# A change to a kernel

A Trainium2 kernel in Tile for eight cores. Each change is traced through the code before it is run; then its result is given, and at the end why.

## The inputs

From the reference program:

~~~python
kernel_name = 'mk_xattn_ffn_d1_seqx_r4_4e5ba6'
~~~

The reference program's inputs, by name, type and shape, before any split over the cores:

~~~text
x: bfloat16 [8, 112, 256]
ctx_768: bfloat16 [8, 375, 192]
L0_xattn_Wq: bfloat16 [256, 256]
L0_xattn_bq: bfloat16 [256]
L0_xattn_Wk: bfloat16 [192, 256]
L0_xattn_bk: bfloat16 [256]
L0_xattn_Wv: bfloat16 [192, 256]
L0_xattn_bv: bfloat16 [256]
L0_xattn_Wo: bfloat16 [256, 256]
L0_xattn_bo: bfloat16 [256]
L0_ffn_W_exp: bfloat16 [256, 1024]
L0_ffn_b_exp: bfloat16 [1024]
L0_ffn_up_weights: bfloat16 [10, 512, 2, 2]
L0_ffn_up_bias: bfloat16 [1024]
L0_ffn_down_weights: bfloat16 [10, 512, 2, 2]
L0_ffn_W_con: bfloat16 [1024, 256]
L0_ffn_b_con: bfloat16 [256]
L0_ffn_down_bias: bfloat16 [256]
~~~

## The kernel

This version passes the check below.

~~~python
import numpy as np
import ml_dtypes
import concourse.bass as bass
from concourse import masks, mybir
BF = mybir.dt.bfloat16
F32 = mybir.dt.float32
ALU = mybir.AluOpType
ACTF = mybir.ActivationFunctionType
T, D, S, CK, H, DH = 112, 256, 375, 192, 16, 16
KP, NCH = 125, 3
I32 = mybir.dt.int32
ET = mybir.EngineType
LENG = [ET.PE, ET.Activation, ET.DVE]
ENGS = {ET.PE, ET.Activation, ET.DVE, ET.Pool, ET.SP}
ALLC = ("core_a", "core_b", "hbm")
def input_shard_spec():
    return {
        "x": (ALLC, None, None),
        "ctx_768": (ALLC, None, None),
        "L0_ffn_W_exp": (None, ALLC),
        "L0_ffn_b_exp": (ALLC,),
        "L0_ffn_up_bias": (ALLC,),
    }
def _block_consts():
    c = np.zeros((128, 7 * 128 + 127), np.float32)
    b, r = np.arange(128)[:, None] // 64, np.arange(128)[:, None] % 64
    i = np.arange(128)[None, :]
    for s in range(7):
        c[:, 128 * s : 128 * s + 128] = ((i >> (s + 1)) == (r >> s)) & (((i >> s) & 1) == b)
        n = 1 << s
        c[:, 896 + n - 1 : 896 + 2 * n - 1] = (r % n) == np.arange(n)[None, :]
    return c.astype(ml_dtypes.bfloat16)
def _sel_consts():
    c = np.zeros((8, 24, 4, 28), np.float32)
    for core in range(8):
        k0, k1, k2 = core & 1, (core >> 1) & 1, core >> 2
        for i0 in range(2):
            c[core, 8 + 2 * k1 + k0, 2 * k2 + i0, i0] = 1
            c[core, 12 + 2 * k2 + k1, 2 * i0 + k0, 14 + i0] = 1
            for i1 in range(2):
                c[core, 4 + 2 * i0 + k0, 2 * k1 + i1, 2 + 2 * i1 + i0] = 1
                c[core, 12 + 4 + 2 * k2 + i0, 2 * i1 + k1, 14 + 2 + 2 * i1 + i0] = 1
                for i2 in range(2):
                    c[core, 2 * i0 + i1, 2 * k0 + i2, 6 + 4 * i2 + 2 * i1 + i0] = 1
                    c[core, 12 + 8 + 2 * i1 + i0, 2 * i2 + k2, 14 + 6 + 4 * i2 + 2 * i1 + i0] = 1
    return c.reshape(8 * 24, 112).astype(ml_dtypes.bfloat16)
SAFE = 72.0
PIECES = ((0, 16), (16, 48), (48, 80), (80, 112))
QUARTER = float(0x3E800000)
def kernel(tc, ins, outs):
    nc = tc.nc
    out = outs[0]
    V, A, G, PE, SP = nc.vector, nc.scalar, nc.gpsimd, nc.tensor, nc.sync
    consts = _block_consts()
    ctab = nc.inline_tensor(np.ascontiguousarray(consts[:, 0:896]), name="ctab")
    dtab = nc.inline_tensor(np.ascontiguousarray(consts[:, 896:]), name="dtab")
    stab = nc.inline_tensor(_sel_consts(), name="stab")
    with (
        tc.sbuf_pool(name="sb", bufs=1) as sb,
        tc.psum_pool(name="ps", bufs=2) as psS,
        tc.psum_pool(name="po", bufs=1) as psO,
        tc.psum_pool(name="pm", bufs=2) as psM,
        tc.psum_pool(name="pf", bufs=1) as psF,
    ):
        def pm(shape, dt=F32):
            return psM.tile(shape, dt, name="pm")
        def pf(shape, dt=F32):
            return psF.tile(shape, dt, name="pf")
        def psc_tile(p=128):
            return psS.tile([p, 2, 512], F32, name="psc")
        def st(shape, dt, name):
            return sb.tile(shape, dt, name=name)
        x_sb = st([T + 1, D], BF, "x_sb")
        ctx_sb = st([KP, NCH, CK], BF, "ctx_sb")
        cst = st([128, 896], BF, "cst")
        dlt = st([128, 127], BF, "dlt")
        sel = st([24, 112], BF, "sel")
        wq = st([128, 2, D], BF, "wq")
        wk = st([96, 2, D], BF, "wk")
        wv = st([96, 2, D], BF, "wv")
        wo4 = st([128, 4, D], BF, "wo4")
        ones = st([KP, 32], BF, "ones")
        bcol = [st([128, 2], BF, f"bcol{i}") for i in range(2)]
        b32 = [st([128, 2], F32, f"b32{i}") for i in range(2)]
        bvb = st([KP, D], BF, "bvb")
        bxb = st([T, 2, D], BF, "bxb")
        bcd = st([T, D], F32, "bcd")
        x1c = st([T, D], F32, "x1c")
        wex = st([128, 2, 128], BF, "wex")
        wexT = st([128, 257], BF, "wexT")
        wco = st([128, 8, D], BF, "wco")
        upb = st([128, 1], BF, "upb")
        upf = st([128, 1], F32, "upf")
        ubc = st([128, 1], F32, "ubc")
        ubj = st([128, 8], F32, "ubj")
        callr = st([128, 8], F32, "callr")
        w789r = st([24, 512], BF, "w789r")
        wrow = st([14, 256], BF, "wrow")
        idt = st([128, 128], BF, "idt")
        hmask = st([128, 4], BF, "hmask")
        vaug = st([KP, NCH, H, 32], BF, "vaug")
        zer = st([128, 512], BF, "zer")
        dummy = st([1, 2], F32, "dummy")
        epst = st([T, 1], F32, "epst")
        hm8 = st([128, 8], BF, "hm8")
        hmf = st([128, 4], F32, "hmf")
        qs0 = st([128, T], BF, "qs0")
        qs1 = st([128, T], BF, "qs1")
        absb = st([128, 2], BF, "absb")
        kmax = [st([128, 1], F32, f"kmax{i}") for i in range(2)]
        qmax = [st([128, 1], BF, f"qmax{i}") for i in range(2)]
        absk = st([128, 1], F32, "absk")
        hmb = st([128, 8], BF, "hmb")
        hk = [st([128, 8], BF, f"hk{i}") for i in range(2)]
        bmax = [st([KP, 1], F32, f"bmax{i}") for i in range(2)]
        shf = st([KP, 1], F32, "shf")
        scl = st([1, 2], I32, "scl")
        sreg = [A.alloc_register(f"sreg{i}") for i in range(2)]
        idb = st([T + 1, T], BF, "idb")
        flag = st([1, 1], I32, "flag")
        ident = idt[:]
        ws = (ins["L0_ffn_up_weights"], ins["L0_ffn_down_weights"])
        g_s = st([128, 257], BF, "g_s")
        g_r = st([128, 8, 257], BF, "g_r")
        u_s = st([128, 257], BF, "u_s")
        u_r = st([128, 8, 257], BF, "u_r")
        d_s = st([128, D], BF, "d_s")
        d_r = st([128, 8, D], BF, "d_r")
        y_s = st([T, D], BF, "y_s")
        y_r = st([T, 8, D], BF, "y_r")
        kT = [st([128, KP * NCH], BF, f"kT{i}") for i in range(2)]
        qb = st([128, 2, 4, T], BF, "qb")
        ctxT = st([96, 2, KP * NCH], BF, "ctxT")
        xnT = st([128, 2, T], BF, "xnT")
        lden = [st([128, 2, T], F32, f"lden{i}") for i in range(2)]
        rden = [st([128, 2, T], F32, f"rden{i}") for i in range(2)]
        attnT = st([128, 4, T], BF, "attnT")
        xn2T = st([128, 2, T], BF, "xn2T")
        gT = st([128, 8, T], BF, "gT")
        def col(i):
            return ins[i].rearrange("(k p) -> p k", k=2)
        def lnorm(src, name, after_stats=None):
            sta = st([T, 6], F32, name + "st")
            mv = st([T, 2], F32, name + "mv")
            sd = st([T, 1], F32, name + "sd")
            rs = st([T, 1], F32, name + "rs")
            o = st([T, D], BF, name + "o")
            V.bn_stats(out=sta[:], in_=src)
            V.bn_aggr(out=mv[:], in_=sta[:])
            A.activation(sd[:], mv[:, 1:2], ACTF.Ln, bias=epst[:])
            A.activation(rs[:], sd[:], ACTF.Exp, scale=-0.5)
            if after_stats:
                after_stats()
            V.tensor_scalar(out=o[:], in0=src, scalar1=mv[:, 0:1], scalar2=rs[:], op0=ALU.subtract, op1=ALU.mult)
            return o
        cctx = tc.collective(
            replica_groups=[list(range(8))],
            shared_outs=[g_r[:], u_r[:], d_r[:], y_r[:]],
            sems=3 + len(PIECES),
        )
        with tc.manual_schedule(engines=ENGS), cctx as cc:
            def rowb(n, p):
                return ins[n].rearrange("(o n) -> o n", o=1).to_broadcast([p, D])
            V.memset(zer[:], 0.0)
            V.memset(wo4[:], 0.0)
            A.dma_start(out=x_sb[0:T], in_=ins["x"][0])
            SP.dma_start(out=ctx_sb[:], in_=ins["ctx_768"][0].rearrange("(p c) d -> p c d", c=NCH))
            A.dma_start(out=wk[:], in_=ins["L0_xattn_Wk"].rearrange("(k p) n -> p k n", k=2))
            A.dma_start(out=wq[:], in_=ins["L0_xattn_Wq"].rearrange("(k p) n -> p k n", k=2))
            masks.make_identity(nc, idt[:])
            G.dma_start(out=bcol[1][:], in_=col("L0_xattn_bk"))
            G.dma_start(out=bcol[0][:], in_=col("L0_xattn_bq"))
            G.memset(idb[96 : T + 1], 1.0)
            G.tensor_copy(idb[0:T], ident[0:T, 0:T])
            pid = SP.partition_id()
            for m in range(2):
                SP.dma_start(out=wrow[7 * m : 7 * m + 7, :], in_=ws[m][0:7, bass.ds(pid * 64, 64)].rearrange("s r a b -> s (r a b)"))
            SP.dma_start(out=dlt[:], in_=dtab[:, :])
            SP.dma_start(out=cst[:], in_=ctab[:, :])
            SP.dma_start(out=wv[:], in_=ins["L0_xattn_Wv"].rearrange("(k p) n -> p k n", k=2))
            for m in range(2):
                SP.dma_start(out=w789r[12 * m : 12 * m + 12, :], in_=ws[m][7:10].rearrange("s (q p) a b -> (s q) (p a b)", q=4))
            SP.dma_start(out=sel[:], in_=stab[bass.ds(pid * 24, 24), :])
            SP.dma_start(out=bvb[:], in_=rowb("L0_xattn_bv", KP))
            SP.dma_start(out=wex[:], in_=ins["L0_ffn_W_exp"].rearrange("(k p) n -> p k n", k=2))
            SP.dma_start(out=wexT[:, 256:257], in_=ins["L0_ffn_b_exp"].rearrange("(p o) -> p o", o=1))
            SP.dma_start(out=wco[:], in_=ins["L0_ffn_W_con"].rearrange("(g p) c -> p g c", g=8))
            for j in range(4):
                SP.dma_start(
                    out=wo4[32 * j : 32 * j + 16],
                    in_=ins["L0_xattn_Wo"].rearrange("(g j d) n -> j d g n", g=4, j=4)[j],
                )
            SP.dma_start(out=x_sb[T : T + 1], in_=ins["L0_xattn_bo"].rearrange("(o n) -> o n", o=1))
            SP.dma_start(out=upb[:], in_=ins["L0_ffn_up_bias"].rearrange("(p o) -> p o", o=1))
            for i, n in enumerate(("L0_ffn_b_con", "L0_ffn_down_bias")):
                SP.dma_start(out=bxb[:, i], in_=rowb(n, T))
            V.memset(dummy[:], 1.0)
            V.memset(vaug[:, :, :, 16:32], 0.0)
            V.memset(ones[:], 1.0)
            V.memset(epst[:], 1e-5)
            def fill(n, out, w=64):
                for i in range(n):
                    PE.matmul(out[:, w * (i % 4) : w * (i % 4) + w], zer[:, 0 : out.shape[0]], zer[:, 0:w], start=True, stop=True)
            A.add_instruction(mybir.InstLoadActFuncSet(name=nc.get_next_instruction_name(), engine=ET.Activation, act_func_set_id=6))
            V.tensor_reduce(out=hmask[:], in_=idt[:].rearrange("p (s h e) -> p h s e", s=2, h=4), axis=mybir.AxisListType.XY, op=ALU.max)
            V.tensor_reduce(out=hm8[:], in_=idt[:].rearrange("p (h e) -> p h e", e=16), axis=mybir.AxisListType.X, op=ALU.max)
            V.tensor_single_scalar(out=hm8[:], in_=hm8[:], scalar=-0.25, op=ALU.mult)
            def ctx_t():
                pcs = [pm([96, NCH, 128], BF), pf([96, NCH, 128], BF)]
                for k in range(2):
                    for c in range(NCH):
                        PE.transpose(pcs[k][:, c, 0:KP], ctx_sb[:, c, 96 * k : 96 * k + 96], ident[:KP, :KP])
                ctv = ctxT[:].rearrange("p k (c n) -> p k c n", c=NCH)
                return ctv, pcs
            def kproj(g, pk, k):
                PE.matmul(pk, wk[:, k, 128 * g : 128 * g + 128], ctxT[:, k], start=(k == 0), stop=(k == 1))
            def kevac(g, pk):
                V.tensor_scalar(out=kT[g][:], in0=pk, scalar1=b32[1][:, g : g + 1], scalar2=None, op0=ALU.add)
            def qproj(g, pq):
                for k in range(2):
                    PE.matmul(pq, wq[:, k, 128 * g : 128 * g + 128], xnT[:, k], start=(k == 0), stop=(k == 1))
            def qmask0():
                for h in (2, 3):
                    A.activation(qb[:, 0, h], qs0[:], ACTF.Identity, scale=hmf[:, h : h + 1])
                G.tensor_tensor(out=qb[:, 0, 1], in0=qs0[:], in1=hmask[:, 1:2].to_broadcast([128, T]), op=ALU.mult)
                V.tensor_scalar(out=qb[:, 0, 0], in0=qs0[:], scalar1=hmf[:, 0:1], scalar2=None, op0=ALU.mult)
            def kbound(i):
                V.tensor_reduce(out=kmax[i][:], in_=kT[0][:] if i == 0 else pk1, axis=mybir.AxisListType.X, op=ALU.max, apply_absolute_value=True)
            def khead(i):
                if i == 1:
                    V.scalar_tensor_tensor(out=hk[1][:], in0=hm8[:], scalar=kmax[1][:], in1=hmb[:], op0=ALU.mult, op1=ALU.add)
                    return
                V.tensor_scalar(out=hk[i][:], in0=hm8[:], scalar1=kmax[i][:], scalar2=None, op0=ALU.mult)
            def qbound(g, pq):
                V.tensor_reduce(out=qmax[g][:], in_=pq[:], axis=mybir.AxisListType.X, op=ALU.max, apply_absolute_value=True)
            def bound(g, pb):
                PE.matmul(pb, qmax[g][:].to_broadcast([128, KP]), hk[g][:], start=True, stop=False)
                PE.matmul(pb, absb[:, g : g + 1].to_broadcast([128, KP]), hk[g][:], start=False, stop=True)
            def least(i, pb):
                V.tensor_reduce(out=bmax[i][:], in_=pb, axis=mybir.AxisListType.X, op=ALU.min)
            def shift():
                V.tensor_scalar(out=shf[:], in0=bmax[0][:], scalar1=SAFE, scalar2=0.0, op0=ALU.add, op1=ALU.min)
            def scale(i):
                V.tensor_scalar(out=scl[:, i : i + 1], in0=bmax[i][0:1, :], scalar1=-SAFE, scalar2=QUARTER, op0=ALU.is_ge, op1=ALU.mult)
            def vproj(c, pv):
                for k in range(2):
                    PE.matmul(pv, ctxT[:, k, KP * c : KP * c + KP], wv[:, k], start=(k == 0), stop=(k == 1))
            def vevac(c, n, pv):
                V.tensor_tensor(
                    out=vaug[:, c : c + n, :, 0:16],
                    in0=pv.rearrange("p c (h d) -> p c h d", h=H),
                    in1=bvb[:].rearrange("p (h d) -> p h d", h=H).unsqueeze(1).to_broadcast([KP, n, H, DH]),
                    op=ALU.add,
                )
            pe, ps = {}, {}
            def scores(g, c):
                psc = psc_tile(KP)
                for q in range(2):
                    PE.matmul(
                        psc[:, q, 0:448],
                        kT[g][64 * q : 64 * q + 64, KP * c : KP * c + KP],
                        qb[64 * q : 64 * q + 64, g],
                        start=True,
                        stop=True,
                    )
                ps[g, c] = psc
            def exps(g, c):
                psc = ps[g, c]
                pexp = st([KP, 8, T], BF, f"pexp{g}{c}")
                src, dst = psc[:, :, 0:448], pexp[:].rearrange("p (q h) t -> p q (h t)", q=2)
                if g == 0 and c == 0:
                    A.activation(dst, src, ACTF.Exp, bias=shf[:], scale=0.25)
                else:
                    A.activation(dst, src, ACTF.Exp, scale=sreg[g])
                pe[g, c] = pexp
            def pvmm(g, c, po):
                for q in range(2):
                    for j in range(4):
                        PE.matmul(
                            po[32 * j : 32 * j + 32, 0, q],
                            vaug[:, c, 8 * g + 4 * q + j],
                            pe[g, c][:, 4 * q + j],
                            start=(c == 0 and q == 0),
                            stop=False,
                        )
                for j in range(4):
                    PE.matmul(
                        po[32 * j : 32 * j + 32, 1],
                        ones[:],
                        pe[g, c][:].rearrange("p (q j) t -> p j q t", q=2)[:, j],
                        start=False,
                        stop=(c == 2),
                    )
            def log_den(g):
                A.activation(lden[g][:], po[g][:, 1], ACTF.Ln)
            def inv_den(g):
                A.activation(rden[g][:], lden[g][:], ACTF.Exp, scale=-1.0)
            def norm(g):
                V.tensor_tensor(out=attnT[:, 2 * g : 2 * g + 2], in0=po[g][:, 0], in1=rden[g][:], op=ALU.mult)
            wsel = st([128, 2, 2, 7], BF, "wsel")
            wexp = st([128, 508], BF, "wexp")
            c78 = st([128, 2, 2, 2], F32, "c78")
            call = st([128, 2, 2, 4], F32, "call")
            c7s = st([128, 2, 14], F32, "c7s")
            dc = st([128, 2, 8, 128], BF, "dc")
            ta = st([128, 2, 64], F32, "ta")
            tb = st([128, 2, 64], F32, "tb")
            mfull = st([128, 2, 128], BF, "mfull")
            mdT = st([128, 128], BF, "mdT")
            def pick():
                pw = pf([128, 2, 14])
                for a in range(2):
                    for b in range(2):
                        PE.matmul(
                            pw[64 * b : 64 * b + 64, a],
                            wrow[:].rearrange("s (r e) -> s r e", e=4)[:, :, 2 * a + b],
                            idt[0:14, 0:14],
                            start=(a == 0),
                            stop=(a == 1),
                        )
                V.tensor_copy(wsel[:].rearrange("p a m s -> p a (m s)"), pw[:])
            def expand(lo, hi):
                for s in range(lo, hi):
                    n = 1 << s
                    G.tensor_tensor(
                        out=wexp[:, 4 * n - 4 : 8 * n - 4].rearrange("p (m a q) -> p m a q", m=2, a=2),
                        in0=wsel[:, :, :, s].rearrange("p a m -> p m a").unsqueeze(3).to_broadcast([128, 2, 2, n]),
                        in1=dlt[:, n - 1 : 2 * n - 1].unsqueeze(1).unsqueeze(1).to_broadcast([128, 2, 2, n]),
                        op=ALU.mult,
                    )
            def compose_mm():
                pfs = pf([128, 508])
                for s in range(7):
                    n = 1 << s
                    seg = slice(4 * n - 4, 8 * n - 4)
                    PE.matmul(pfs[:, seg], cst[:, 128 * s : 128 * s + 128], wexp[:, seg], start=(s == 0), stop=(s == 6))
                return pfs
            def compose(pfs, between):
                V.tensor_copy(ta[:, :, 0:2], pfs[:, 0:4].rearrange("p (m a) -> p m a", m=2))
                cur, nxt = ta, tb
                for s in range(1, 6):
                    if s in between:
                        between[s]()
                    n = 1 << s
                    V.tensor_tensor(
                        out=nxt[:, :, 0 : 2 * n].rearrange("p m (a q) -> p m a q", a=2),
                        in0=cur[:, :, 0:n].unsqueeze(2).to_broadcast([128, 2, 2, n]),
                        in1=pfs[:, 4 * n - 4 : 8 * n - 4].rearrange("p (m a q) -> p m a q", m=2, a=2),
                        op=ALU.mult,
                    )
                    cur, nxt = nxt, cur
                return cur
            def compose_last(pfs, cur, m):
                V.tensor_tensor(
                    out=mfull[:, m].rearrange("p (a q) -> p a q", a=2),
                    in0=cur[:, m].unsqueeze(1).to_broadcast([128, 2, 64]),
                    in1=pfs[:, 252:508].rearrange("p (m a q) -> p m a q", m=2, a=2)[:, m],
                    op=ALU.mult,
                )
            def cross_mm():
                pcs = pf([128, 28])
                for e in range(4):
                    PE.matmul(pcs[:], w789r[:].rearrange("r (p e) -> r p e", e=4)[:, :, e], sel[:, 28 * e : 28 * e + 28], start=(e == 0), stop=(e == 3))
                return pcs
            def cross_evac(pcs):
                V.tensor_copy(c7s[:], pcs[:].rearrange("p (m v) -> p m v", m=2))
            def cross():
                G.tensor_tensor(
                    out=c78[:],
                    in0=c7s[:, :, 2:6].rearrange("p m (a g) -> p m a g", a=2),
                    in1=c7s[:, :, 0:2].unsqueeze(2).to_broadcast([128, 2, 2, 2]),
                    op=ALU.mult,
                )
                G.tensor_tensor(
                    out=call[:],
                    in0=c7s[:, :, 6:14].rearrange("p m (a g) -> p m a g", a=2),
                    in1=c78[:].rearrange("p m a g -> p m (a g)").unsqueeze(2).to_broadcast([128, 2, 2, 4]),
                    op=ALU.mult,
                )
            def diags():
                G.tensor_tensor(
                    out=dc[:, 0],
                    in0=ident.unsqueeze(1).to_broadcast([128, 8, 128]),
                    in1=call[:].rearrange("p m a g -> p m (a g)")[:, 0].unsqueeze(2).to_broadcast([128, 8, 128]),
                    op=ALU.mult,
                )
            def down(lo, hi):
                for g in range(lo, hi):
                    V.tensor_scalar(out=dc[:, 1, g], in0=mdT[:], scalar1=call[:].rearrange("p m a g -> p m (a g)")[:, 1, g : g + 1], scalar2=None, op0=ALU.mult)
            def wex_t0():
                pw = pm([128, 2, 128], BF)
                for k in range(2):
                    PE.transpose(pw[:, k], wex[:, k], ident)
                return pw
            def wex_t1(pw):
                V.tensor_copy(wexT[:, 0:256].rearrange("p (k n) -> p k n", k=2), pw[:])
            def gmap():
                pg = pm([128, 257])
                PE.matmul(pg[:], mfull[:, 0], wexT[:], start=True, stop=True)
                return pg
            def ei(b):
                return 4 * (b & 1) + 2 * ((b >> 1) & 1) + (b >> 2)
            psc0, psc1 = psc_tile(), psc_tile()
            fill(10, psc0[:, 0], 128)
            fill(20, psc0[:, 0])
            ctv, pcs = ctx_t()
            fill(6, psc0[:, 1])
            G.tensor_copy(hmf[:], hmask[:])
            G.tensor_copy(b32[1][:], bcol[1][:])
            G.tensor_copy(b32[0][:], bcol[0][:])
            xn = lnorm(x_sb[0:T], "ln1", lambda: [V.tensor_copy(ctv[:, k], pcs[k][:, :, 0:KP]) for k in range(2)])
            pk = pm([128, KP * NCH])
            px = pm([128, 2, T], BF)
            kproj(0, pk[:], 0)
            kproj(0, pk[:], 1)
            for k in range(2):
                PE.transpose(px[:, k], xn[:, 128 * k : 128 * k + 128], ident[:T, :T])
            V.tensor_copy(xnT[:], px[:])
            A.activation(kT[0][:], pk[:], ACTF.Identity, bias=b32[1][:, 0:1])
            pk1 = psc1[:, 0, 0 : KP * NCH]
            pq = [psc1[:, 1, 0:T], pm([128, T])]
            pick()
            V.scalar_tensor_tensor(out=absk[:], in0=b32[1][:, 1:2], scalar=-1.0, in1=b32[1][:, 1:2], op0=ALU.mult, op1=ALU.max)
            V.tensor_scalar(out=hmb[:], in0=hm8[:], scalar1=absk[:], scalar2=None, op0=ALU.mult)
            fill(6, psc0[:, 1])
            expand(0, 3)
            qproj(0, pq[0])
            fill(20, psc0[:, 1])
            kbound(0)
            V.scalar_tensor_tensor(out=absb[:], in0=b32[0][:], scalar=-1.0, in1=b32[0][:], op0=ALU.mult, op1=ALU.max)
            A.activation(qs0[:], pq[0], ACTF.Identity, bias=b32[0][:, 0:1])
            khead(0)
            qbound(0, qs0)
            qmask0()
            expand(3, 7)
            kproj(1, pk1, 0)
            kproj(1, pk1, 1)
            qproj(1, pq[1][:])
            kbound(1)
            A.activation(qs1[:], pq[1][:], ACTF.Identity, bias=b32[0][:, 1:2])
            A.activation(kT[1][:], pk1, ACTF.Identity, bias=b32[1][:, 1:2])
            fill(8, psc0[:, 1])
            pb0 = pm([KP, 8])
            bound(0, pb0[:])
            pb = psO.tile([KP, 2, D], F32, name="po")
            least(0, pb0[:])
            shift()
            scale(0)
            scores(0, 0)
            px7 = cross_mm()
            exps(0, 0)
            A.reg_load(sreg[0], scl[:, 0:1])
            vproj(0, pb[:, 0])
            scores(0, 1)
            exps(0, 1)
            cross_evac(px7)
            qbound(1, qs1)
            khead(1)
            vevac(0, 1, pb[:, 0:1])
            G.tensor_tensor(out=qb[:, 1], in0=qs1[:].unsqueeze(1).to_broadcast([128, 4, T]), in1=hmask[:].unsqueeze(2).to_broadcast([128, 4, T]), op=ALU.mult)
            cross()
            diags()
            pfs = compose_mm()
            pw = wex_t0()
            pb2 = pm([KP, 8])
            bound(1, pb2[:])
            scores(0, 2)
            exps(0, 2)
            vproj(1, pb[:, 1])
            pv2 = pm([KP, D])
            def unsafe_flag():
                V.tensor_scalar(out=flag[:], in0=bmax[0][0:1, :], scalar1=bmax[1][0:1, :], scalar2=-SAFE, op0=ALU.min, op1=ALU.is_lt)
            cur = compose(pfs, {2: lambda: least(1, pb2[:]), 3: lambda: scale(1), 4: unsafe_flag, 5: lambda: wex_t1(pw)})
            A.reg_load(sreg[1], scl[:, 1:2])
            vproj(2, pv2[:])
            scores(1, 0)
            exps(1, 0)
            compose_last(pfs, cur, 0)
            compose_last(pfs, cur, 1)
            vevac(1, 1, pb[:, 1:2])
            unsafe = nc.values_load(flag[0:1, 0:1], engines=LENG, min_val=0, max_val=1)
            scores(1, 1)
            exps(1, 1)
            pg = gmap()
            po = [psO.tile([128, 2, 2, T], F32, name="po"), pm([128, 2, 2, T])]
            pmt = pf([128, 128], BF)
            PE.transpose(pmt[:], mfull[:, 1], ident)
            V.tensor_copy(g_s[:], pg[:])
            V.tensor_copy(mdT[:], pmt[:])
            vevac(2, 1, pv2[:].unsqueeze(1))
            n = cc.remote_dma_broadcast_einops(g_r[:], g_s[:], remote_sem=cc.sems[0], repeat="R p f -> S p R f")
            scores(1, 2)
            exps(1, 2)
            pvmm(0, 0, po[0])
            pvmm(0, 1, po[0])
            pvmm(0, 2, po[0])
            pvmm(1, 0, po[1])
            with tc.If(unsafe > 0):
                sc = st([T, S], F32, "sc")
                mx = st([T, 1], F32, "mx")
                pr = st([T, S], BF, "pr")
                for h in range(H):
                    q, j = h // 4 % 2, h % 4
                    ps1 = psS.tile([T, S], F32, name="psc")[:]
                    PE.matmul(ps1, qb[64 * q : 64 * q + 64, h // 8, j], kT[h // 8][64 * q : 64 * q + 64], start=True, stop=True)
                    V.tensor_scalar(out=sc[:], in0=ps1, scalar1=0.25, scalar2=1e4, op0=ALU.mult, op1=ALU.min)
                    V.tensor_single_scalar(out=sc[:], in_=sc[:], scalar=-1e4, op=ALU.max)
                    V.tensor_reduce(out=mx[:], in_=sc[:], axis=mybir.AxisListType.X, op=ALU.max)
                    V.tensor_scalar(out=sc[:], in0=sc[:], scalar1=mx[:], scalar2=None, op0=ALU.subtract)
                    A.activation(pr[:], sc[:], ACTF.Exp)
                    pt1 = psS.tile([KP, NCH, 128], BF, name="psc")
                    for c in range(NCH):
                        PE.transpose(pt1[:, c, 0:T], pr[:, KP * c : KP * c + KP], ident[:T, :T])
                    for c in range(NCH):
                        V.tensor_copy(pe[h // 8, c][:, h % 8], pt1[:, c, 0:T])
                for c in range(NCH):
                    pvmm(0, c, po[0])
                pvmm(1, 0, po[1])
            pvmm(1, 1, po[1])
            down(0, 8)
            G.tensor_copy(upf[:], upb[:])
            G.tensor_copy(
                callr[:].rearrange("p (z y x) -> p z y x", z=2, y=2),
                call[:].rearrange("p m a g -> p m (a g)")[:, 0].rearrange("p (x y z) -> p z y x", x=2, y=2),
            )
            G.tensor_tensor(out=bcd[:], in0=bxb[:, 0], in1=bxb[:, 1], op=ALU.add)
            pvmm(1, 2, po[1])
            log_den(0)
            log_den(1)
            inv_den(0)
            inv_den(1)
            pX = psc_tile()[:, 0, 0:D]
            def xmm(lo, hi):
                for g in range(lo, hi):
                    PE.matmul(pX, dc[:, 1, g], wco[:, g], start=(g == 0), stop=(g == 7))
            px1 = pm([T, D])[:]
            PE.matmul(px1, idb[:], x_sb[:], start=True, stop=False)
            pus = pf([128, 256])
            cc.wait_inc(cc.sems[0], n, acquire=[g_r[:]])
            def usum(k):
                for r in range(8):
                    PE.matmul(pus[:, 128 * k : 128 * k + 128], g_r[:, r, 128 * k : 128 * k + 128], dc[:, 0, ei(r)], start=(r == 0 and k == 0), stop=(r == 7 and k == 1))
            V.tensor_tensor_reduce(
                out=ubj[:],
                in0=g_r[:, :, 256],
                in1=callr[:],
                scale=1.0,
                scalar=upf[:],
                op0=ALU.mult,
                op1=ALU.add,
                accum_out=ubc[:],
            )
            V.tensor_copy(u_s[:, 256:257], ubc[:])
            norm(0)
            norm(1)
            usum(0)
            usum(1)
            A.copy(u_s[:, 0:256], pus[:])
            n1 = cc.remote_dma_broadcast_einops(u_r[:], u_s[:], remote_sem=cc.sems[1], repeat="R p f -> S p R f")
            xmm(0, 1)
            for b in range(4):
                PE.matmul(px1, attnT[:, b], wo4[:, b], start=False, stop=(b == 3))
            xmm(1, 8)
            sta = st([T, 6], F32, "ln2st")
            mv = st([T, 2], F32, "ln2mv")
            sd = st([T, 1], F32, "ln2sd")
            rs = st([T, 1], F32, "ln2rs")
            xc = st([T, D], BF, "ln2xc")
            dg = st([T, T], BF, "ln2dg")
            V.bn_stats(out=sta[:], in_=px1)
            V.bn_aggr(out=mv[:], in_=sta[:])
            A.activation(sd[:], mv[:, 1:2], ACTF.Ln, bias=epst[:])
            A.copy(d_s[:], pX)
            A.activation(rs[:], sd[:], ACTF.Exp, scale=-0.5)
            V.tensor_scalar(out=xc[:], in0=px1, scalar1=mv[:, 0:1], scalar2=None, op0=ALU.subtract)
            V.tensor_scalar(out=dg[:], in0=ident[0:T, 0:T], scalar1=rs[:], scalar2=None, op0=ALU.mult)
            n3 = cc.remote_dma_broadcast_einops(d_r[:], d_s[:], remote_sem=cc.sems[2], repeat="R p f -> S p R f")
            A.activation(dummy[:, 1:2], epst[0:1, :], ACTF.Gelu)
            px2 = pm([128, 2, T])
            for k in range(2):
                PE.matmul(px2[:, k], xc[:, 128 * k : 128 * k + 128], dg[:], start=(k == 0), stop=(k == 1))
            V.tensor_copy(xn2T[:], px2[:])
            V.tensor_tensor(out=x1c[:], in0=px1, in1=bcd[:], op=ALU.add)
            cc.wait_inc(cc.sems[1], n1, acquire=[u_r[:]])
            cc.wait_inc(cc.sems[2], n3, acquire=[d_r[:]])
            chunks = ((0, 3, psc_tile()[:, 0]), (3, 6, psc_tile()[:, 0]), (6, 8, pf([128, 2 * T])))
            def hbias(lo, hi, ph):
                PE.matmul(ph[:, 0 : T * (hi - lo)], ident, u_r[:, lo:hi, 256:257].to_broadcast([128, hi - lo, T]), start=True, stop=False)
            hbias(*chunks[0])
            hbias(*chunks[1])
            py = psO.tile([T, 512], F32, name="po")
            for i, (lo, hi, ph) in enumerate(chunks):
                if i == 2:
                    hbias(lo, hi, ph)
                for g in range(lo, hi):
                    for k in range(2):
                        PE.matmul(ph[:, T * (g - lo) : T * (g - lo) + T], u_r[:, g, 128 * k : 128 * k + 128], xn2T[:, k], start=False, stop=(g == hi - 1 and k == 1))
                A.activation(gT[:, lo:hi].rearrange("p g t -> p (g t)"), ph[:, 0 : T * (hi - lo)], ACTF.Gelu)
            py = py[:, 0:D]
            for g in range(8):
                PE.matmul(py, gT[:, g], d_r[:, g], start=(g == 0), stop=(g == 7))
            V.tensor_tensor(out=y_s[:], in0=py, in1=x1c[:], op=ALU.add)
            ns = [cc.remote_dma_broadcast_einops(y_r[a:b], y_s[a:b], remote_sem=cc.sems[3 + i], repeat="R p f -> S p R f") for i, (a, b) in enumerate(PIECES)]
            for i, (a, b) in enumerate(PIECES):
                cc.wait_inc(cc.sems[3 + i], ns[i], acquire=[y_r[a:b]])
                SP.dma_start(out=out[:, a:b].rearrange("r p f -> p r f"), in_=y_r[a:b])
~~~

## The check

Each version is built for the chip and then run in the instruction-level simulator with its race detector on. The run must end, and the outputs must be finite and agree with the reference within bounds. A version can fail by a data race, a semaphore race, a deadlock, NaN or inf, wrong values, a read of memory that it has not written, or a refusal by the build. The simulator fills memory that was never written with NaN and refuses most reads of bytes that still belong to an earlier tile. Tile gives a tile its slot at its first write; tiles of one tag take their slots in the order in which the code first writes them, while other ready work may be reordered; a deadlock over slots is found when the kernel is built.

## Change 1, to the kernel above

~~~diff
--- before.py
+++ after.py
@@ -328,13 +328,11 @@
                         in1=dlt[:, n - 1 : 2 * n - 1].unsqueeze(1).unsqueeze(1).to_broadcast([128, 2, 2, n]),
                         op=ALU.mult,
                     )
-            def compose_mm():
-                pfs = pf([128, 508])
-                for s in range(7):
+            def compose_mm(pfs, lo, hi):
+                for s in range(lo, hi):
                     n = 1 << s
                     seg = slice(4 * n - 4, 8 * n - 4)
-                    PE.matmul(pfs[:, seg], cst[:, 128 * s : 128 * s + 128], wexp[:, seg], start=(s == 0), stop=(s == 6))
-                return pfs
+                    PE.matmul(pfs[:, seg], cst[:, 128 * s : 128 * s + 128], wexp[:, seg], start=True, stop=True)
             def compose(pfs, between):
                 V.tensor_copy(ta[:, :, 0:2], pfs[:, 0:4].rearrange("p (m a) -> p m a", m=2))
                 cur, nxt = ta, tb
@@ -358,7 +356,7 @@
                     op=ALU.mult,
                 )
             def cross_mm():
-                pcs = pf([128, 28])
+                pcs = pm([128, 28])
                 for e in range(4):
                     PE.matmul(pcs[:], w789r[:].rearrange("r (p e) -> r p e", e=4)[:, :, e], sel[:, 28 * e : 28 * e + 28], start=(e == 0), stop=(e == 3))
                 return pcs
@@ -448,47 +446,57 @@
             scale(0)
             scores(0, 0)
             px7 = cross_mm()
+            pfs = pf([128, 508])
+            compose_mm(pfs, 0, 6)
             exps(0, 0)
             A.reg_load(sreg[0], scl[:, 0:1])
             vproj(0, pb[:, 0])
             scores(0, 1)
             exps(0, 1)
-            cross_evac(px7)
-            qbound(1, qs1)
-            khead(1)
-            vevac(0, 1, pb[:, 0:1])
             G.tensor_tensor(out=qb[:, 1], in0=qs1[:].unsqueeze(1).to_broadcast([128, 4, T]), in1=hmask[:].unsqueeze(2).to_broadcast([128, 4, T]), op=ALU.mult)
             cross()
             diags()
-            pfs = compose_mm()
+            compose_mm(pfs, 6, 7)
             pw = wex_t0()
             pb2 = pm([KP, 8])
             bound(1, pb2[:])
             scores(0, 2)
             exps(0, 2)
             vproj(1, pb[:, 1])
-            pv2 = pm([KP, D])
             def unsafe_flag():
                 V.tensor_scalar(out=flag[:], in0=bmax[0][0:1, :], scalar1=bmax[1][0:1, :], scalar2=-SAFE, op0=ALU.min, op1=ALU.is_lt)
-            cur = compose(pfs, {2: lambda: least(1, pb2[:]), 3: lambda: scale(1), 4: unsafe_flag, 5: lambda: wex_t1(pw)})
+            cur = compose(
+                pfs,
+                {
+                    1: lambda: cross_evac(px7),
+                    2: lambda: qbound(1, qs1),
+                    3: lambda: khead(1),
+                    4: lambda: vevac(0, 1, pb[:, 0:1]),
+                    5: lambda: least(1, pb2[:]),
+                },
+            )
+            scale(1)
+            unsafe_flag()
+            wex_t1(pw)
             A.reg_load(sreg[1], scl[:, 1:2])
-            vproj(2, pv2[:])
+            compose_last(pfs, cur, 0)
             scores(1, 0)
             exps(1, 0)
-            compose_last(pfs, cur, 0)
+            pv2 = pm([KP, D])
+            pg = gmap()
+            vproj(2, pv2[:])
             compose_last(pfs, cur, 1)
             vevac(1, 1, pb[:, 1:2])
-            unsafe = nc.values_load(flag[0:1, 0:1], engines=LENG, min_val=0, max_val=1)
+            V.tensor_copy(g_s[:], pg[:])
+            n = cc.remote_dma_broadcast_einops(g_r[:], g_s[:], remote_sem=cc.sems[0], repeat="R p f -> S p R f")
             scores(1, 1)
             exps(1, 1)
-            pg = gmap()
-            po = [psO.tile([128, 2, 2, T], F32, name="po"), pm([128, 2, 2, T])]
+            unsafe = nc.values_load(flag[0:1, 0:1], engines=LENG, min_val=0, max_val=1)
             pmt = pf([128, 128], BF)
             PE.transpose(pmt[:], mfull[:, 1], ident)
-            V.tensor_copy(g_s[:], pg[:])
+            po = [psO.tile([128, 2, 2, T], F32, name="po"), pm([128, 2, 2, T])]
             V.tensor_copy(mdT[:], pmt[:])
             vevac(2, 1, pv2[:].unsqueeze(1))
-            n = cc.remote_dma_broadcast_einops(g_r[:], g_s[:], remote_sem=cc.sems[0], repeat="R p f -> S p R f")
             scores(1, 2)
             exps(1, 2)
             pvmm(0, 0, po[0])
~~~

### Trace

1. The diff, hunk by hunk.
 - `compose_mm(pfs, lo, hi)`: takes the tile as an argument; each of seven matmuls now has `start=True, stop=True`. Touches the "pf" bank, columns 0..507.
 - `cross_mm`: its [128, 28] tile moves from tag "pf" (1 slot) to tag "pm" (2 slots).
 - Main body: `pfs` allocated after `px7`; segments 0..5 multiplied before `exps(0, 0)`, segment 6 after `diags()`.
 - `cross_evac(px7)`, `qbound(1, qs1)`, `khead(1)`, `vevac(0, ...)` leave their place before `cross()` and become callbacks 1..4 of `compose`; `least(1, ...)` becomes callback 5. Touches c7s, qmax[1], hk[1], vaug, bmax[1].
 - `scale(1)`, `unsafe_flag()`, `wex_t1(pw)` follow `compose`.
 - `compose_last(pfs, cur, 0)`, `gmap`, `vproj(2)`, the g_s copy and the broadcast on sems[0] move earlier; `pv2`, `po` and `values_load` move.

2. Flags in `compose_mm`. Segment s covers 4n-4 to 8n-4: s=0 gives 0:4, s=3 gives 28:60, s=6 gives 252:508. The seven are disjoint, and none accumulates. Does a later `start=True` harm an earlier segment? The Trainium skill's PSUM page says `first_mm` clears the written bits of the bank and not the data, and bytes that the matmul does not write stay readable. Segment values survive. 508 floats are 2032 bytes, within one bank. Closed.

3. Inputs of segments 0..5. `expand(0, 3)` and `expand(3, 7)` are both issued on G before `compose_mm(pfs, 0, 6)` in the code, and `cst` is loaded at the top. The "pf" slot was last held by the tile of `pick()`, whose reader `V.tensor_copy(wsel...)` precedes. Closed.

4. Tag "pm", two slots, by first write: pcs[0], pk, px, pq[1], pb0, px7, pw, pb2, then pg (`gmap` writes before `vproj(2)`), pv2, po[1].
 - px7 takes the slot of pq[1], whose reader is `A.activation(qs1...)`, already issued. pw takes that of pb0 after `least(0, pb0[:])`.
 - pb2 needs px7 released. The only reader of px7 is `cross_evac`, now in `compose` at s=1. On V the copies before it need pfs only, and segment 6 is on PE ahead of `bound(1, pb2[:])`. So PE waits at pb2 for V, while V reaches `cross_evac` without needing pb2. No slot cycle from that edge alone.
 - po[1] waits for pg or pv2; the g_s copy and `vevac(2, ...)` both stand before `pvmm(1, 0, po[1])`. Closed for slots.

5. Who writes c7s before `cross()`? `cross()` reads `c7s[:, :, 2:6]` and `c7s[:, :, 0:2]`, then `c7s[:, :, 6:14]`. The only writer of c7s is `V.tensor_copy(c7s[:], ...)` in `cross_evac`. The lambda `1: lambda: cross_evac(px7)` runs only when `compose` is called, at `if s in between: between[s]()` with s=1. The call `cur = compose(...)` is after `cross()` and `diags()` in program text. Could the tracked dependencies still put the write first? Dependencies are drawn from the access history as instructions are traced: the read is traced with no earlier write, so it has no producer to wait for. The later write becomes a write after a read and has to wait for `cross()`. The order is therefore fixed the wrong way round, on every schedule.

6. What then is read? c7s is an `st` tile of bufs=1 with its own name, so no earlier iteration filled it. Its 28 floats per partition are not written by any instruction before `cross()`. As a tile gets its slot at its first write, c7s has not even a slot when G reads it. The read is of never-written memory, and downstream `c78`, `call`, `dc` and `callr` would all be built from it.

7. Second place of the same kind: `bound(1, pb2[:])` issues matmuls with `qmax[1][:].to_broadcast([128, KP])` and `hk[1][:]`. `qmax[1]` is written only by `qbound(1, qs1)` (callback 2), `hk[1]` only by `khead(1)` (callback 3). Both are run from `compose`, after `bound(1, ...)` in the trace. `absb` is written earlier, but `hk[1]` and `qmax[1]` are not. This too is a read before any write. The bound that chooses the `unsafe` branch would rest on it.

8. Remaining callbacks. `vevac(0, ...)` reads pb[:, 0], written by `vproj(0, ...)`; `vproj(1, pb[:, 1])` then has `start=True` in the same bank, which clears bits and leaves the data. The first reader of vaug chunk 0 is `pvmm(0, 0, ...)`, far later. `kmax[1]` comes from `kbound(1)`, issued early. Closed.

9. Tail. `gmap` reads `mfull[:, 0]`, written by `compose_last(pfs, cur, 0)` just above, and `wexT`, written by `wex_t1(pw)`, while column 256 is a DMA. `compose_last(pfs, cur, 1)` precedes the transpose of `mfull[:, 1]`, and releases pfs for pmt. g_s is copied before its broadcast. `flag` is written before `values_load`. `scl[:, 1:2]` is written before its `reg_load`. Closed.

10. Could the failure show under another name? A read of a tile without a slot may stop the build, either as a refusal or as a scheduling deadlock. If it ran, NaN would flow through `call`. How the builder reports an unallocated tile is not in the printed lines. The root is the same in each case, and the most direct name is a read of memory never written.

11. Weighing. Steps 5 and 7 are certain on every schedule; `cross()` comes first in the code, `bound(1, ...)` second. Nothing else found. The forecast is a failure by a read of `c7s` before its write, with a deadlock at build or NaN as less likely faces of it.

Verdict before the run: it reads memory that it has not written, or goes out of bounds (chance of passing: 2 in 100).

### Result

The version read memory that it had not written, or went out of bounds.

~~~text
concourse.bass_interp.WorkerFailure: Worker process crashed during simulation: 1 (exit code 1), 2 (exit code 1), 3 (exit code 1), 4 (exit code 1), 5 (exit code 1), 6 (exit code 1), 7 (exit code 1), 8 (exit code 1)
Worker 1 raised RuntimeError: Attempt to read data for sbuf tensor c7s_235 (id: 83) accessed memory that's uninitialized
(The other workers' errors are in this exception's `raised`, and on stderr.)
~~~

## Trying a fix

Step 5 already found it: c7s_235 (id 83) is the `c7s` read by `cross()`. Its second place, in step 7, is `qmax[1]` and `hk[1]` under `bound(1, pb2[:])`. All three producers must precede those readers; callbacks 1 to 3 move, while 4 and 5 stay.

~~~diff
--- before.py
+++ after.py
@@ -454,4 +454,7 @@
             scores(0, 1)
             exps(0, 1)
+            cross_evac(px7)
+            qbound(1, qs1)
+            khead(1)
             G.tensor_tensor(out=qb[:, 1], in0=qs1[:].unsqueeze(1).to_broadcast([128, 4, T]), in1=hmask[:].unsqueeze(2).to_broadcast([128, 4, T]), op=ALU.mult)
             cross()
@@ -469,7 +472,4 @@
                 pfs,
                 {
-                    1: lambda: cross_evac(px7),
-                    2: lambda: qbound(1, qs1),
-                    3: lambda: khead(1),
                     4: lambda: vevac(0, 1, pb[:, 0:1]),
                     5: lambda: least(1, pb2[:]),
~~~

The three writes now stand before `cross()` and `bound(1, pb2[:])`, and px7 is released before pb2 needs its slot. The early segments, `gmap` and the broadcast stay moved. The remaining risk is in the new flags: later `start=True` matmuls clear bits over segments of pfs and over `pb[:, 0]`, whose data stay readable. The order of slots closes on every engine, so a pass is likely. Chance of passing: 88 in 100.

The patched version passed the check.

The pass confirms that the three writes, issued before `cross()` and `bound(1, pb2[:])`, cure the fault (simulated; the patched version was not run on a chip). The two reorderings were not tested apart. The flags over `pb[:, 0]` are not new: `vproj` is unchanged, and only `vevac(0, ...)` now comes after `vproj(1, pb[:, 1])`. Given up is the interleaving of `cross_evac`, `qbound` and `khead` with the steps of `compose`. For `c7s`, another place to mend is `cross()` with `diags()`, moved behind `compose` (not tried).

## Why change 1 failed

The deciding rule comes from the code and from how accesses are tracked: a deferred callback is issued where it is run, not where it is listed, and a read traced with no earlier write has no producer to wait for. Before the change, direct calls stood ahead of both readers. A chip would be harmed too (not run): `cross()` would take whatever bytes lay in SBUF, and `call` feeds both weight maps.

The trace in hindsight. Steps 5 and 7 decided it and both hold in the code. The failing run names only the tile of step 5; step 7's fault was mended in the same patch, so no run showed it by itself. Step 6's finding of an unwritten read stands. Step 10's doubt is settled: the build neither refused nor deadlocked, which also bears out step 4's finding of no slot cycle. Its "If it ran, NaN would flow through `call`" did not come about, because the simulator stopped at the read of `c7s`. Step 1 is false in one item: it lists `vproj(2)` among the lines that move earlier, but `vproj(2, pv2[:])` moves from before `scores(1, 0)` to after `exps(1, 0)` and `gmap()`. The forecast did not rest on it.

To carry over. When direct calls are moved into callbacks that a later function runs, place each callback's writes at the point where that function is called, and check that every reader of those tiles comes after it.
